# A change to a kernel

A Trainium2 kernel in Tile. Each change is traced through the code before it is run; then its result is given, and at the end why.

## The inputs

From the reference program:

~~~python
kernel_name = 'mk_macaron_d1_jaxref_r8_cac156'
_drawn_inputs = setup_inputs
def setup_inputs(seed: int=0):
    np.random.seed(seed)
    _w = jnp.asarray
    def _L0_attn_setup():
        import jax, jax.numpy as jnp
        import numpy as np
        B, M, D, H, K, V = (4, 256, 128, 16, 64, 64)
        key = jax.random.key(seed)
        ks = jax.random.split(key, 5)
        return {'x': jax.random.normal(ks[0], (B, M, D), dtype=jnp.float32), 'P_q': jax.random.normal(ks[1], (H, D, K), dtype=jnp.float32) * 0.02, 'P_k': jax.random.normal(ks[2], (H, D, K), dtype=jnp.float32) * 0.02, 'P_v': jax.random.normal(ks[3], (H, D, V), dtype=jnp.float32) * 0.02, 'P_o': jax.random.normal(ks[4], (H, D, V), dtype=jnp.float32) * 0.02}
    _L0_attn_in = _L0_attn_setup()
    def _L0_ffn_setup():
        import jax, jax.numpy as jnp
        import numpy as np
        B, S, H = (2, 256, 128)
        E, F, K = (64, 64, 8)
        G, TG = (8, 4)
        SCALE = 2.5
        F_SH = 64
        def _gate(x, gate_w, gate_bias):
            scores = jax.nn.sigmoid(x @ gate_w.T)
            sc = scores + gate_bias[None, :]
            T = x.shape[0]
            group_scores = jax.lax.top_k(sc.reshape(T, G, E // G), 2)[0].sum(-1)
            _, gidx = jax.lax.top_k(group_scores, TG)
            gmask = jnp.zeros((T, G), sc.dtype).at[jnp.arange(T)[:, None], gidx].set(1.0)
            smask = jnp.repeat(gmask, E // G, axis=1)
            masked = jnp.where(smask > 0, sc, -jnp.inf)
            _, tidx = jax.lax.top_k(masked, K)
            tw = jnp.take_along_axis(scores, tidx, axis=1)
            tw = tw / (tw.sum(-1, keepdims=True) + 1e-20)
            return (tidx, tw * SCALE)
        key = jax.random.key(seed)
        ks = jax.random.split(key, 9)
        def w(k, shape, fan_in):
            return jax.random.normal(k, shape, jnp.float32) / np.float32(np.sqrt(fan_in))
        return {'hidden_states': jax.random.normal(ks[0], (B, S, H), jnp.float32), 'gate_w': w(ks[1], (E, H), H), 'gate_bias': jax.random.normal(ks[2], (E,), jnp.float32) * 0.01, 'We_gate': w(ks[3], (E, H, F), H), 'We_up': w(ks[4], (E, H, F), H), 'We_down': w(ks[5], (E, F, H), F), 'Ws_gate': w(ks[6], (H, F_SH), H), 'Ws_up': w(ks[7], (H, F_SH), H), 'Ws_down': w(ks[8], (F_SH, H), F_SH)}
    _L0_ffn_in = _L0_ffn_setup()
    _d = {'L0_attn_x': _L0_attn_in['x'], 'L0_attn_P_q': _L0_attn_in['P_q'], 'L0_attn_P_k': _L0_attn_in['P_k'], 'L0_attn_P_v': _L0_attn_in['P_v'], 'L0_attn_P_o': _L0_attn_in['P_o'], 'L0_ffn_gate_w': _L0_ffn_in['gate_w'], 'L0_ffn_gate_bias': _L0_ffn_in['gate_bias'], 'L0_ffn_We_gate': _L0_ffn_in['We_gate'], 'L0_ffn_We_up': _L0_ffn_in['We_up'], 'L0_ffn_We_down': _L0_ffn_in['We_down'], 'L0_ffn_Ws_gate': _L0_ffn_in['Ws_gate'], 'L0_ffn_Ws_up': _L0_ffn_in['Ws_up'], 'L0_ffn_Ws_down': _L0_ffn_in['Ws_down']}
    _x0 = _d['L0_attn_x']
    _d['L0_attn_x'] = jax.random.normal(jax.random.fold_in(jax.random.key(seed), 1), (16, 256, 128), dtype=_x0.dtype)
    del _x0
    return _d
def setup_inputs(seed=0):
    import zlib
    import numpy as np
    out = dict(_drawn_inputs(seed))
    spreads = {}
    factors = {'L0_attn_P_q': 6.67, 'L0_attn_P_k': 8.0}
    for name, (base, spread) in spreads.items():
        noise = np.random.default_rng([zlib.crc32(name.encode()), seed]).standard_normal(out[name].shape)
        drawn = base * np.exp(spread * noise) if base else spread * noise
        out[name] = jnp.asarray(drawn.astype(out[name].dtype))
    for name, factor in factors.items():
        out[name] = (out[name] * factor).astype(out[name].dtype)
    return out
~~~

## The kernel

This version passes the check below. Parts that the changes do not touch are left out, as marked.

~~~python
from contextlib import ExitStack
import concourse.bass as bass
import concourse.tile as tile
from concourse import mybir
from concourse.bass import ds
from concourse.bass_types import dram_disjoint_views
from concourse.masks import make_identity
from concourse._compat import with_exitstack
F32 = mybir.dt.float32
F16 = mybir.dt.float16
BF16 = mybir.dt.bfloat16
I32 = mybir.dt.int32
AF = mybir.ActivationFunctionType
ALU = mybir.AluOpType
AX = mybir.AxisListType
ENG = mybir.EngineType
PSUM = bass.MemoryType.PSUM
P = 128
D = 128
B = 16
H = 16
NE = 64
G = 8
EPG = 8
# ... lines 25 to 35 stand in the diff
    tc: tile.TileContext,
    x_in: bass.AP,
    P_q: bass.AP,
    P_k: bass.AP,
    P_v: bass.AP,
    P_o: bass.AP,
    gate_w: bass.AP,
    gate_bias: bass.AP,
    We_gate: bass.AP,
    We_up: bass.AP,
    We_down: bass.AP,
    Ws_gate: bass.AP,
    Ws_up: bass.AP,
    Ws_down: bass.AP,
    out: bass.AP,
# ... lines 51 to 56 stand in the diff
    ps = ctx.enter_context(tc.tile_pool(name="ps", bufs=2, space=PSUM))
    def pst(tag, shape, dt=F32, bufs=2):
        return ps.tile(shape, dt, tag=tag, name="ps" + tag, bufs=bufs)
    def psA(shape, dt=F32):
        return pst("A", shape, dt, 2)
    def psB(shape, dt=F32):
        return pst("B", shape, dt, 2)
    def psC(shape, dt=F32):
        return pst("C", shape, dt, 2)
    def psD(shape, dt=F32):
# ... lines 67 to 79 stand in the diff
                if g is None:
                    more = False
# ... lines 82 to 88 stand in the diff
    for q in range(4):
        nc.sync.dma_start(out=X[:, q * 8 : q * 8 + 8, :], in_=xv[:, q * 8 : q * 8 + 8, :])
    idf = const.tile([P, P], F32, name="idf")
# ... lines 92 to 105 stand in the diff
    V.tensor_copy(ones16, onef)
    trf = wk.tile([P, P], F32, tag="xn", name="trf", bufs=3)
    GP.affine_select(trf, onef, pattern=[[1, P]], compare_op=ALU.is_gt, fill=0.0, base=0, channel_multiplier=-1)
    tri16 = const.tile([P, P], F16, name="tri16")
# ... lines 110 to 124 stand in the diff
    def split(dst_h, dst_l, src, scale=WS):
        S.activation(dst_h, src, AF.Copy, scale=scale)
        V.scalar_tensor_tensor(dst_l, src, scale, dst_h, ALU.mult, ALU.subtract)
    gwf = const.tile([NE, D], F32, name="gwf")
    nc.sync.dma_start(out=gwf, in_=gate_w)
    gw = const.tile([P, 2, NE], F16, name="gw")
    pt = psD([P, 512])
    PE.transpose(pt[:, :NE], gwf, idf[:NE, :NE])
    split(gw[:, 0, :], gw[:, 1, :], pt[:, :NE])
    def load_ffn_weights():
        for o, w in ((OG, We_gate), (OU, We_up)):
            wv = w.rearrange("(g e) d f -> d g e f", g=G)
            for g in range(G):
                st = wk.tile([P, 512], F32, tag="yg", name="wst", bufs=2)
                nc.sync.dma_start(out=st.rearrange("p (e f) -> p e f", e=EPG), in_=wv[:, g])
                split(WA[:, g, o : o + 512], WA[:, g, o + 512 : o + 1024], st)
        wv = We_down.rearrange("(g c t) f d -> (t f) g c d", g=G, c=4)
        wv = We_down.rearrange("(g c t) f d -> t f g c d", g=G, c=4)
        for g in range(G):
            st = wk.tile([P, 512], F32, tag="yg", name="wst", bufs=2)
            for t in range(2):
# ... lines 146 to 151 stand in the diff
        nc.sync.dma_start(out=st[0:64, 128:256], in_=Ws_down)
        nc.sync.dma_start(out=st[64:128, 128:256], in_=Ws_down)
        split(wsg[:, 0, :], wsg[:, 1, :], st[:, 0:128])
        split(wsd[:, 0, :], wsd[:, 1, :], st[:, 128:256])
    wsg = const.tile([P, 2, 128], F16, name="wsg")
    wsd = const.tile([P, 2, 128], F16, name="wsd")
    wq = const.tile([P, 2, 1024], F16, name="wq")
    wkk = const.tile([P, 2, 1024], F16, name="wkk")
    wv_ = const.tile([P, 2, 1024], F16, name="wv_")
    wo = const.tile([P, 2, 8, 128], F16, name="wo")
    def load_attn_weights():
        for dst, w, sc in ((wq, P_q, WS), (wkk, P_k, WS), (wv_, P_v, 64.0)):
            wv = w.rearrange("h d k -> d h k")
            for q in range(2):
                st = wk.tile([P, 512], F32, tag="yg", name="wst", bufs=2)
                nc.sync.dma_start(out=st.rearrange("p (h k) -> p h k", h=8), in_=wv[:, q * 8 : q * 8 + 8, :])
                split(dst[:, 0, q * 512 : q * 512 + 512], dst[:, 1, q * 512 : q * 512 + 512], st, sc)
        wv = P_o.rearrange("h d v -> d h v")
        for q in range(2):
            st = wk.tile([P, 512], F32, tag="yg", name="wst", bufs=2)
            nc.sync.dma_start(out=st.rearrange("p (h k) -> p h k", h=8), in_=wv[:, q * 8 : q * 8 + 8, :])
            pt = psD([P, 512])
            for j in range(4):
# ... lines 175 to 186 stand in the diff
        V.tensor_scalar(yi.bitcast(I32), v.bitcast(I32), 1, None, ALU.logical_shift_right)
        V.tensor_scalar(rs.bitcast(I32), yi.bitcast(I32), -1.0, float(0x5F3759DF), ALU.mult, ALU.add)
        for _ in range(3):
            V.tensor_mul(a, rs, rs)
            V.scalar_tensor_tensor(b, a, -0.5, v, ALU.mult, ALU.mult)
            V.scalar_tensor_tensor(rs, b, 1.5, rs, ALU.add, ALU.mult)
        return mv, rs
    def normalize(t, mv, rs, h, l):
        xn = wk.tile([P, D], F32, tag="xn", name="xn", bufs=3)
# ... lines 196 to 209 stand in the diff
            for i in range(4):
                for k in range(2):
                    PE.transpose(pt[:, i, k, :], r16[:, q * 4 + i, k * 128 : k * 128 + 128], id16)
            S.copy(xT, pt)
            pl = psD([P, 4, NE])
            for i in range(4):
# ... lines 216 to 222 stand in the diff
                PE.matmul(pg[:, i, :], xT[:, i, 1, :], wsg[:, 0, :], start=False, stop=False)
                PE.matmul(pg[:, i, :], xT[:, i, 0, :], wsg[:, 1, :], start=False, stop=True)
            s = wk.tile([P, 4, 64], F32, tag="ss", name="ss")
            S.activation(s, pg[:, :, 0:64], AF.Silu, scale=1.0 / WS)
            hm = wk.tile([P, 4, 64], F32, tag="sh", name="sh")
            V.tensor_mul(hm, pg[:, :, 64:128], s)
            ph = psC([P, 2, 128])
            for j in range(2):
                PE.transpose(ph[:, j, :], hm[:, 2 * j : 2 * j + 2, :].rearrange("p a b -> p (a b)"), idf)
            hh = wk.tile([P, 2, 128], F16, tag="shh", name="shh")
            hl = wk.tile([P, 2, 128], F16, tag="shl", name="shl")
            S.copy(hh, ph)
            V.tensor_sub(hl, ph, hh)
            pys = [psB([P, 2, 128]) for _ in range(2)]
            for i in range(4):
                r0 = 64 * (i % 2)
                py = pys[i % 2]
                a, b = hh[r0 : r0 + 64, i // 2, :], hl[r0 : r0 + 64, i // 2, :]
                PE.matmul(py[:, i // 2, :], a, wsd[r0 : r0 + 64, 0, :], start=True, stop=False)
                PE.matmul(py[:, i // 2, :], b, wsd[r0 : r0 + 64, 0, :], start=False, stop=False)
                PE.matmul(py[:, i // 2, :], a, wsd[r0 : r0 + 64, 1, :], start=False, stop=True)
# ... lines 244 to 255 stand in the diff
        V.tensor_tensor(mn, sc[:, :, 0:4], sc[:, :, 4:8], ALU.min)
        mq = rt.tile([P, 4, N, 2], F32, tag="r0", name="mq")
        m2, n2, l2 = mq[:, 0], mq[:, 1], mq[:, 2]
        V.tensor_tensor(m2, mx[:, :, 0:2], mx[:, :, 2:4], ALU.max)
        V.tensor_tensor(n2, mx[:, :, 0:2], mx[:, :, 2:4], ALU.min)
        V.tensor_tensor(l2, mn[:, :, 0:2], mn[:, :, 2:4], ALU.max)
        V.tensor_tensor(l2, l2, n2, ALU.max)
        m1 = rt.tile([P, N], F32, tag="r8", name="m1")
        n1 = rt.tile([P, N], F32, tag="r9", name="n1")
        V.tensor_tensor(m1, m2[:, :, 0], m2[:, :, 1], ALU.max)
        V.tensor_tensor(n1, m2[:, :, 0], m2[:, :, 1], ALU.min)
# ... lines 267 to 301 stand in the diff
            V.tensor_tensor(cum[:, t + 1, :], cum[:, t, :], sel[:, t, :], ALU.add)
        pr = psD([P, (CT + 1) * G])
        PE.matmul(pr[:, : CT * G], ones16, cum[:, :CT, :].rearrange("p t g -> p (t g)"), start=True, stop=False)
        PE.matmul(pr[:, : CT * G], tri16, sel.rearrange("p t g -> p (t g)"), start=False, stop=True)
        PE.matmul(pr[:, CT * G :], ones16, cum[:, CT, :], start=True, stop=True)
# ... lines 307 to 318 stand in the diff
        sl = rt.tile([P, CT, G], F32, tag="r24", name="sl")
        V.tensor_tensor(sl, rank[:, :CT, :], base.unsqueeze(1).to_broadcast([P, CT, G]), ALU.add)
        V.tensor_tensor(sl, sl, sel, ALU.mult)
        s8 = rt.tile([P, CT, G], F32, tag="r25", name="s8")
        for t in range(CT):
# ... lines 324 to 330 stand in the diff
        tgs = rt.tile([P, ST], F32, tag="r27", name="tgs")
        V.tensor_reduce(tgs, tgf, AX.X, ALU.add)
# ... lines 333 to 338 stand in the diff
                    out=XV[c][t * 4 + k],
                    out_offset=bass.IndirectOffsetOnAxis(ap=ix[:, t, k : k + 1], axis=0),
# ... lines 341 to 347 stand in the diff
            _, v = nc.values_load_multi_w_load_instructions(
                gid[0:1, t4 : t4 + 4], engines=[e], min_val=0, max_val=G - 1,
                skip_runtime_bounds_check_because="a group's index by construction")
# ... lines 351 to 424 stand in the diff
                    out=yg[:, k, :],
                    out_offset=None,
# ... lines 427 to 448 stand in the diff
            for i in range(2):
                PE.transpose(pt[:, 2 * k + i, :], xa[:, k, i, :], id16)
        xT = wk.tile([P, 2, 256], F16, tag="xTa", name="xTa")
        S.copy(xT.rearrange("p a b -> p (a b)"), pt.rearrange("p a b -> p (a b)"))
        vh = vones[b % 2]
        vl = wk.tile([P, 2, H, 64], F16, tag="vl", name="vl")
        def values(n, j):
            pv = psE([P, 8, 64])
            pvf = pv.rearrange("p a b -> p (a b)")
            xh, xl = xT[:, 0, n * 128 : n * 128 + 128], xT[:, 1, n * 128 : n * 128 + 128]
            js = slice(j * 512, j * 512 + 512)
            PE.matmul(pvf, xh, wv_[:, 0, js], start=True, stop=False)
# ... lines 461 to 463 left out
            S.copy(a, pv)
            V.tensor_sub(vl[:, n, j * 8 : j * 8 + 8, :], pv, a)
        ob = [wk.tile([P, H, 64], F32, tag="ob", name="ob", bufs=3) for _ in range(2)]
        def heads(hp):
            if hp % 4 == 0:
                for n in range(2):
                    values(n, hp // 4)
            pq = psA([P, 2, 256])
            for k, w in enumerate((wq, wkk)):
                hs = slice(hp * 128, hp * 128 + 128)
                PE.matmul(pq[:, k, :], w[:, 0, hs], xT[:, 0, :], start=True, stop=False)
                PE.matmul(pq[:, k, :], w[:, 0, hs], xT[:, 1, :], start=False, stop=False)
                PE.matmul(pq[:, k, :], w[:, 1, hs], xT[:, 0, :], start=False, stop=True)
            qh = wk.tile([P, 2, 256], F16, tag="hh", name="qh", bufs=3)
            ql = wk.tile([P, 2, 256], F16, tag="hl", name="ql", bufs=3)
# ... lines 479 to 503 stand in the diff
            for j in range(2):
                pT = psC([P, 384])
                for k in range(3):
                    PE.transpose(pT[:, k * 128 : k * 128 + 128], prs[j][:, k * 128 : k * 128 + 128], idf)
                ph = wk.tile([P, 384], F16, tag="ph", name="ph", bufs=4)
                pL = wk.tile([P, 384], F16, tag="pL", name="pL", bufs=4)
                S.copy(ph, pT)
                V.tensor_sub(pL, pT, ph)
                phs.append((ph, pL))
            yield
            po = psD([P, 2, 2, 65])
            for j in range(2):
                h = hp * 2 + j
                ph, pL = phs[j]
                for m in range(2):
                    for n in range(m + 1):
                        cs = slice((m + n) * 128, (m + n) * 128 + 128)
                        PE.matmul(po[:, m, j, :], ph[:, cs], vh[:, n, h, :], start=n == 0, stop=False)
                        PE.matmul(po[:, m, j, 0:64], ph[:, cs], vl[:, n, h, :], start=False, stop=False)
# ... lines 523 to 525 left out
            for m in range(2):
                V.tensor_tensor(ob[m][:, hp * 2 : hp * 2 + 2, :], po[:, m, :, 0:64], rc[:, m].unsqueeze(2).to_broadcast([P, 2, 64]), ALU.mult)
        def project(m):
            obm = ob[m].rearrange("p a b -> p (a b)")
            oh = wk.tile([P, 8, 128], F16, tag="xr", name="oh", bufs=3)
            ol = wk.tile([P, 8, 128], F16, tag="ys", name="ol", bufs=3)
            yield
            yield
            yield
            for q in range(2):
                pt = psC([P, 4, 128])
                for k in range(4):
                    PE.transpose(pt[:, k, :], obm[:, (q * 4 + k) * 128 : (q * 4 + k) * 128 + 128], idf)
                S.copy(oh[:, q * 4 : q * 4 + 4, :], pt)
                V.tensor_sub(ol[:, q * 4 : q * 4 + 4, :], pt, oh[:, q * 4 : q * 4 + 4, :])
            yield
            py = psE([P, 128])
            for k in range(8):
                PE.matmul(py, oh[:, k, :], wo[:, 0, k, :], start=k == 0, stop=False)
                PE.matmul(py, oh[:, k, :], wo[:, 1, k, :], start=False, stop=False)
                PE.matmul(py, ol[:, k, :], wo[:, 0, k, :], start=False, stop=k == 7)
            xs = X[:, 2 * b + m, :]
            V.scalar_tensor_tensor(xs, py, 1.0 / 4096.0, xs, ALU.mult, ALU.add)
        for hp in range(H // 2):
# ... lines 550 to 573 stand in the diff
def kernel(**inputs):
    import numpy as _np
    import concourse.bacc as _bacc
    import concourse.tile as _tile
    from concourse import mybir as _mybir
    from concourse.bass_utils import run_bass_kernel_spmd as _run
    nc = _bacc.Bacc("TRN2", target_bir_lowering=False, num_devices=1)
    arrays, args = {}, []
    for name in _INS:
        a = _np.ascontiguousarray(inputs[name])
        arrays[f"in_{name}_dram"] = a
        args.append(nc.dram_tensor(f"in_{name}_dram", a.shape, _mybir.dt.from_np(a.dtype), kind="ExternalInput").ap())
    for i, (shape, dtype) in enumerate(_OUTS):
        dt = _mybir.dt.from_np(_np.dtype(dtype))
        args.append(nc.dram_tensor(f"out_{i}_dram", shape, dt, kind="ExternalOutput").ap())
# ... lines 589 to 591 left out
    got = tuple(r.results[0][f"out_{i}_dram"] for i in range(len(_OUTS)))
    return got[0]
~~~

## The check

Each version is built for the chip and then run in the instruction-level simulator with its race detector on. The run must end, and the outputs must be finite and agree with the reference within bounds. A version can fail by a data race, a semaphore race, a deadlock, NaN or inf, wrong values, a read of memory that it has not written, or a refusal by the build. The simulator fills memory that was never written with NaN and refuses most reads of bytes that still belong to an earlier tile. Tile gives a tile its slot at its first write; tiles of one tag take their slots in the order in which the code first writes them, while other ready work may be reordered; a deadlock over slots is found when the kernel is built.

## Change 1, to the kernel above

~~~diff
--- before.py
+++ after.py
@@ -25,11 +25,15 @@
 SCALE = 2.5
 EPS = 1e-5
 NT = 32
-NCHUNK = 2
-CT = NT // NCHUNK
-ST = 4 * CT + 7
+CHUNKS = (16, 16)
+NCHUNK = len(CHUNKS)
+START = tuple(sum(CHUNKS[:c]) for c in range(NCHUNK))
+CTM = max(CHUNKS)
+STM = 4 * CTM + 7
 WS = 16.0
 BIG = 1.0e30
+LAG = 4
+RATE = 2
 @with_exitstack
 def kernel_body(
     ctx: ExitStack,
@@ -51,6 +55,7 @@
 ):
     nc = tc.nc
     V, S, PE, GP = nc.vector, nc.scalar, nc.tensor, nc.gpsimd
+    HENG = V
     const = ctx.enter_context(tc.tile_pool(name="const", bufs=1))
     wk = ctx.enter_context(tc.tile_pool(name="wk", bufs=2))
     rt = ctx.enter_context(tc.tile_pool(name="rt", bufs=1))
@@ -67,13 +72,23 @@
         return pst("D", shape, dt, 1)
     def psE(shape, dt=F32):
         return pst("E", shape, dt, 1)
+    bg = []
+    def tick(n=1):
+        while n and bg:
+            if next(bg[0], bg) is bg:
+                bg.pop(0)
+            else:
+                n -= 1
+    def drain():
+        while bg:
+            tick()
     def pipe(items):
         live = []
         items = iter(items)
         more = True
         while more or live:
             for g in list(live):
-                if next(g, self_end) is self_end:
+                if next(g, live) is live:
                     live.remove(g)
             if more:
                 g = next(items, None)
@@ -82,7 +97,7 @@
                 else:
                     next(g)
                     live.append(g)
-    self_end = object()
+            tick()
     X = const.tile([P, NT, D], F32, name="X")
     xv = x_in.rearrange("b (c p) d -> p (b c) d", p=P)
     ov = out.rearrange("b (c p) d -> p (b c) d", p=P)
@@ -92,14 +107,11 @@
     make_identity(nc, idf)
     id16 = const.tile([P, P], F16, name="id16")
     V.tensor_copy(id16, idf)
-    idb = const.tile([P, P], BF16, name="idb")
-    V.tensor_copy(idb, idf)
     zer = wk.tile([P, P], F32, tag="yl", name="zer", bufs=2)
     GP.memset(zer, 0.0)
-    cmf = wk.tile([P, P], F32, tag="xn", name="cmf", bufs=3)
-    GP.affine_select(cmf, zer, pattern=[[-1, P]], compare_op=ALU.is_ge, fill=-BIG, base=0, channel_multiplier=1)
-    cmask = const.tile([P, P], BF16, name="cmask")
-    V.tensor_copy(cmask, cmf)
+    cmask = const.tile([P, 2 * P], F32, name="cmask")
+    GP.memset(cmask[:, :P], 0.0)
+    GP.affine_select(cmask[:, P:], zer, pattern=[[-1, P]], compare_op=ALU.is_ge, fill=-BIG, base=0, channel_multiplier=1)
     onef = wk.tile([P, P], F32, tag="xn", name="onef", bufs=3)
     GP.memset(onef, 1.0)
     ones16 = const.tile([P, P], F16, name="ones16")
@@ -110,15 +122,15 @@
     V.tensor_copy(tri16, trf)
     biasb = const.tile([P, NE], F32, name="biasb")
     nc.sync.dma_start(out=biasb, in_=gate_bias.rearrange("(a e) -> a e", a=1).to_broadcast([P, NE]))
-    th128 = const.tile([P, G, CT], F32, name="th128")
-    GP.iota(th128, pattern=[[0, G], [128, CT]], base=0, channel_multiplier=0, allow_small_or_imprecise_dtypes=True)
-    XS = [nc.dram_tensor(f"xslots{c}", (ST * P, 192), F32, kind="Internal").ap() for c in range(NCHUNK)]
-    YS = [nc.dram_tensor(f"yslots{c}", (ST * P, D), F32, kind="Internal").ap() for c in range(NCHUNK)]
+    th128 = const.tile([P, G, CTM], F32, name="th128")
+    GP.iota(th128, pattern=[[0, G], [128, CTM]], base=0, channel_multiplier=0, allow_small_or_imprecise_dtypes=True)
+    XS = [nc.dram_tensor(f"xslots{c}", ((4 * CHUNKS[c] + 7) * P, 192), F32, kind="Internal").ap() for c in range(NCHUNK)]
+    YS = [nc.dram_tensor(f"yslots{c}", ((4 * CHUNKS[c] + 7) * P, D), F32, kind="Internal").ap() for c in range(NCHUNK)]
     zrow = const.tile([P, 192], F32, name="zrow")
     GP.memset(zrow, 0.0)
     for c in range(NCHUNK):
-        nc.scalar.dma_start(out=XS[c].rearrange("(p a) b -> p a b", p=P), in_=zrow.unsqueeze(1).to_broadcast([P, ST, 192]))
-    XV = {c: dram_disjoint_views(XS[c][:, :], CT * 4) for c in range(NCHUNK)}
+        nc.scalar.dma_start(out=XS[c].rearrange("(p a) b -> p a b", p=P), in_=zrow.unsqueeze(1).to_broadcast([P, 4 * CHUNKS[c] + 7, 192]))
+    XV = {c: dram_disjoint_views(XS[c][:, :], CHUNKS[c] * 4) for c in range(NCHUNK)}
     OG, OU, OD = 0, 1024, 2048
     WA = const.tile([P, G, 3072], F16, name="WA")
     WAd = WA[:, :, OD : OD + 1024].rearrange("p g (c t d) -> p g c t d", c=4, t=2)
@@ -146,6 +158,7 @@
                 nc.sync.dma_start(out=st[t * 64 : t * 64 + 64, :].rearrange("p (c d) -> p c d", c=4), in_=wv[t, :, g])
             st4 = st.rearrange("p (c d) -> p c d", c=4)
             split(WAd[:, g, :, 0, :], WAd[:, g, :, 1, :], st4)
+    def load_shared():
         st = wk.tile([P, 512], F32, tag="yg", name="wst", bufs=2)
         nc.sync.dma_start(out=st[:, 0:64], in_=Ws_gate)
         nc.sync.dma_start(out=st[:, 64:128], in_=Ws_up)
@@ -175,12 +188,12 @@
                 PE.transpose(pt[:, j * 128 : j * 128 + 128], st[:, j * 128 : j * 128 + 128], idf)
             split(wo[:, 0, q * 4 : q * 4 + 4, :].rearrange("p a b -> p (a b)"), wo[:, 1, q * 4 : q * 4 + 4, :].rearrange("p a b -> p (a b)"), pt, 64.0)
     def ln_stats(t0, n, tag):
-        st = wk.tile([P, n, 6], F32, tag=tag + "b", name="bn", bufs=1)
+        st = wk.tile([P, n, 6], F32, tag="lb", name="bn", bufs=1)
         mv = wk.tile([P, n, 2], F32, tag=tag + "m", name="mv", bufs=2)
         for i in range(n):
             V.bn_stats(st[:, i, :], X[:, t0 + i, :])
             V.bn_aggr(mv[:, i, :], st[:, i, :])
-        w = wk.tile([P, 4, n], F32, tag=tag + "w", name="lw", bufs=1)
+        w = wk.tile([P, 4, n], F32, tag="lw", name="lw", bufs=1)
         rs = wk.tile([P, n], F32, tag=tag + "r", name="rs", bufs=2)
         v, yi, a, b = (w[:, k, :] for k in range(4))
         V.tensor_scalar(v, mv[:, :, 1], EPS, None, ALU.add)
@@ -196,14 +209,12 @@
         V.tensor_scalar(xn, X[:, t, :], mv[:, 0:1], rs, ALU.subtract, ALU.mult)
         S.copy(h, xn)
         V.tensor_sub(l, xn, h)
-    def route(c, f):
-        t0 = c * CT
-        rows = rt.tile([P, CT, 192], F32, tag="rows", name="rows", bufs=1)
-        r16 = rows[:, :, 0:128].bitcast(F16)
-        th = rt.tile([P, CT, NE], F32, tag="r0", name="th")
-        mv, rs = ln_stats(t0, CT, "lf")
-        for q in range(CT // 4):
+    def route_part(t0, ho, HT, rows, r16, mv, rs, sel_all):
+        th = rt.tile([P, HT, NE], F32, tag="r0", name="th")
+        for q in range(ho // 4, (ho + HT) // 4):
             for i in range(q * 4, q * 4 + 4):
+                if i % 2 == 0:
+                    yield
                 normalize(t0 + i, mv[:, i, :], rs[:, i : i + 1], r16[:, i, 0:128], r16[:, i, 128:256])
             xT = wk.tile([P, 4, 2, 128], F16, tag="t1", name="xTr", bufs=2)
             pt = psD([P, 4, 2, 128], F16)
@@ -216,7 +227,8 @@
                 PE.matmul(pl[:, i, :], xT[:, i, 0, :], gw[:, 0, :], start=True, stop=False)
                 PE.matmul(pl[:, i, :], xT[:, i, 1, :], gw[:, 0, :], start=False, stop=False)
                 PE.matmul(pl[:, i, :], xT[:, i, 0, :], gw[:, 1, :], start=False, stop=True)
-            S.activation(th[:, q * 4 : q * 4 + 4, :], pl, AF.Tanh, scale=0.5 / WS)
+            S.activation(th[:, q * 4 - ho : q * 4 + 4 - ho, :], pl, AF.Tanh, scale=0.5 / WS)
+            yield
             pg = psA([P, 4, 128])
             for i in range(4):
                 PE.matmul(pg[:, i, :], xT[:, i, 0, :], wsg[:, 0, :], start=True, stop=False)
@@ -244,12 +256,13 @@
             for k in range(2):
                 xs = X[:, t0 + q * 4 + k : t0 + q * 4 + 4 : 2, :]
                 V.scalar_tensor_tensor(xs, pys[k], 0.5 / (WS * WS), xs, ALU.mult, ALU.add)
-        sg = rt.tile([P, CT, NE], F32, tag="r1", name="sg")
+        sg = rt.tile([P, HT, NE], F32, tag="r1", name="sg")
         V.tensor_scalar(sg, th, 0.5, 0.5, ALU.mult, ALU.add)
-        sc = rt.tile([P, CT * G, EPG], F32, tag="r2", name="sc")
-        sc3 = sc.rearrange("p (t g) e -> p t (g e)", t=CT)
-        V.tensor_tensor(sc3, sg, biasb.unsqueeze(1).to_broadcast([P, CT, NE]), ALU.add)
-        N = CT * G
+        sc = rt.tile([P, HT * G, EPG], F32, tag="r2", name="sc")
+        sc3 = sc.rearrange("p (t g) e -> p t (g e)", t=HT)
+        V.tensor_tensor(sc3, sg, biasb.unsqueeze(1).to_broadcast([P, HT, NE]), ALU.add)
+        yield
+        N = HT * G
         mm = rt.tile([P, 2, N, 4], F32, tag="r17", name="mm")
         mx, mn = mm[:, 0], mm[:, 1]
         V.tensor_tensor(mx, sc[:, :, 0:4], sc[:, :, 4:8], ALU.max)
@@ -267,35 +280,51 @@
         l1 = rt.tile([P, N], F32, tag="r10", name="l1")
         V.tensor_tensor(l1, l2[:, :, 0], l2[:, :, 1], ALU.max)
         V.tensor_tensor(l1, l1, n1, ALU.max)
-        gs = rt.tile([P, CT, G], F32, tag="r11", name="gs")
+        gs = rt.tile([P, HT, G], F32, tag="r11", name="gs")
         V.tensor_tensor(gs.rearrange("p t g -> p (t g)"), m1, l1, ALU.add)
-        g8 = rt.tile([P, CT, G], F32, tag="r12", name="g8")
-        for t in range(CT):
+        yield
+        g8 = rt.tile([P, HT, G], F32, tag="r12", name="g8")
+        for t in range(HT):
             V.max(g8[:, t, :], gs[:, t, :])
         V.memset(g8[:, :, 4:8], -2.0 * BIG)
-        gr = rt.tile([P, CT, G], F32, tag="r13", name="gr")
-        for t in range(CT):
+        gr = rt.tile([P, HT, G], F32, tag="r13", name="gr")
+        for t in range(HT):
             V.match_replace(gr[:, t, :], g8[:, t, :], gs[:, t, :], -BIG)
+        yield
         gbig = rt.tile([P, N], F32, tag="r14", name="gbig")
-        sel = rt.tile([P, CT, G], F16, tag="r15", name="sel")
+        sel = sel_all[:, ho : ho + HT, :]
         grf = gr.rearrange("p t g -> p (t g)")
         V.tensor_scalar(sel.rearrange("p t g -> p (t g)"), grf, -0.5 * BIG, None, ALU.is_lt)
         V.tensor_scalar(gbig, sel.rearrange("p t g -> p (t g)"), 2.0 * BIG, -BIG, ALU.mult, ALU.add)
         mk = rt.tile([P, N, EPG], F32, tag="r0", name="mk")
         V.tensor_tensor(mk, sc, gbig.unsqueeze(2).to_broadcast([P, N, EPG]), ALU.min)
-        mk3 = mk.rearrange("p (t g) e -> p t (g e)", t=CT)
-        e8 = rt.tile([P, CT, 8], F32, tag="r16", name="e8")
-        mr = rt.tile([P, CT, NE], F32, tag="r17", name="mr")
-        for t in range(CT):
+        mk3 = mk.rearrange("p (t g) e -> p t (g e)", t=HT)
+        yield
+        e8 = rt.tile([P, HT, 8], F32, tag="r16", name="e8")
+        mr = rt.tile([P, HT, NE], F32, tag="r17", name="mr")
+        for t in range(HT):
             V.max(e8[:, t, :], mk3[:, t, :])
             V.match_replace(mr[:, t, :], e8[:, t, :], mk3[:, t, :], -2.0 * BIG)
+            if t % 4 == 3:
+                yield
+        yield
         V.scalar_tensor_tensor(mr, mr, -1.5 * BIG, sg, ALU.is_lt, ALU.mult)
-        ws = rt.tile([P, CT], F32, tag="r18", name="ws")
+        ws = rt.tile([P, HT], F32, tag="r18", name="ws")
         V.tensor_reduce(ws, mr, AX.X, ALU.add)
         V.tensor_scalar(ws, ws, 1e-20, None, ALU.add)
         V.reciprocal(ws, ws)
         V.tensor_scalar(ws, ws, SCALE, None, ALU.mult)
-        V.tensor_tensor(rows[:, :, 128:192], mr, ws.unsqueeze(2).to_broadcast([P, CT, NE]), ALU.mult)
+        V.tensor_tensor(rows[:, ho : ho + HT, 128:192], mr, ws.unsqueeze(2).to_broadcast([P, HT, NE]), ALU.mult)
+    def route(c, f, res):
+        t0, CT = START[c], CHUNKS[c]
+        ST = 4 * CT + 7
+        rows = rt.tile([P, CT, 192], F32, tag="rows", name="rows", bufs=1)
+        r16 = rows[:, :, 0:128].bitcast(F16)
+        mv, rs = ln_stats(t0, CT, "lf")
+        sel = rt.tile([P, CT, G], F16, tag="r15", name="sel")
+        for ho in range(0, CT, 8):
+            yield from route_part(t0, ho, min(8, CT - ho), rows, r16, mv, rs, sel)
+        yield
         cum = rt.tile([P, CT + 1, G], F16, tag="r19", name="cum")
         V.memset(cum[:, 0, :], 0.0)
         for t in range(CT):
@@ -307,12 +336,13 @@
         rank = rt.tile([P, CT + 1, G], F32, tag="r20", name="rank")
         S.copy(rank.rearrange("p t g -> p (t g)"), pr)
         tg = rt.tile([P, G, CT], F32, tag="r21", name="tg")
-        V.tensor_tensor(tg, rank[:, CT, :].unsqueeze(2).to_broadcast([P, G, CT]), th128, ALU.is_gt)
+        V.tensor_tensor(tg, rank[:, CT, :].unsqueeze(2).to_broadcast([P, G, CT]), th128[:, :, :CT], ALU.is_gt)
         end = rt.tile([P, 4, G], F32, tag="r22", name="end")
         V.tensor_reduce(end[:, 0, :], tg, AX.X, ALU.add)
         for k, d in enumerate((1, 2, 4)):
             V.tensor_copy(end[:, k + 1, :d], end[:, k, :d])
             V.tensor_tensor(end[:, k + 1, d:], end[:, k, d:], end[:, k, : G - d], ALU.add)
+        yield
         base = rt.tile([P, G], F32, tag="r23", name="base")
         V.memset(base[:, 0:1], 1.0)
         V.tensor_scalar(base[:, 1:G], end[:, 3, 0 : G - 1], 128.0, 1.0, ALU.mult, ALU.add)
@@ -324,7 +354,7 @@
             V.max(s8[:, t, :], sl[:, t, :])
         ix = rt.tile([P, CT, 4], I32, tag="ix", name="ix", bufs=2)
         V.tensor_scalar(ix, s8[:, :, 0:4], -1.0, None, ALU.add)
-        iotile = rt.tile([P, ST, G - 1], F32, tag="r17", name="iotile")
+        iotile = rt.tile([P, ST, G - 1], F32, tag="r1", name="iotile")
         GP.iota(iotile, pattern=[[1, ST], [0, G - 1]], base=0, channel_multiplier=0, allow_small_or_imprecise_dtypes=True)
         tgf = rt.tile([P, ST, G - 1], F32, tag="r2", name="tgf")
         V.tensor_tensor(tgf, iotile, end[:, 3, 0 : G - 1].unsqueeze(1).to_broadcast([P, ST, G - 1]), ALU.is_ge)
@@ -333,6 +363,8 @@
         gid = rt.tile([P, ST + 1], I32, tag="gid", name="gid", bufs=2)
         V.memset(gid[:, ST:], 0)
         V.tensor_copy(gid[:, :ST], tgs)
+        res.extend((ix, gid))
+        yield
         for t in range(CT):
             for k in range(4):
                 GP.indirect_dma_start(
@@ -341,7 +373,7 @@
                     in_=rows[:, t, :],
                     in_offset=None,
                 )
-        return ix, gid
+                yield
     def load_ids(gid, t4):
         got = []
         for e in (ENG.PE, ENG.SP):
@@ -351,74 +383,94 @@
             got.append(v)
         return got
     marks = []
-    def experts(c, gid):
+    def experts(c, gid, rate):
+        ST = 4 * CHUNKS[c] + 7
         xsv = XS[c].rearrange("(t p) w -> p t w", p=P)
         ysv = YS[c].rearrange("(t p) w -> p t w", p=P)
-        def item(t4, i, n, gv, xr, cw, ys, mk):
-            g = gv[i]
-            def W(o, w):
-                return WA[:, ds(g, 1), o : o + w].rearrange("p a b -> p (a b)")
+        st = {}
+        def load(t):
+            i = t % 4
+            if i == 0:
+                n = min(4, ST - t)
+                with ExitStack() as es:
+                    if marks:
+                        for m in marks:
+                            es.enter_context(tc.issue_after(m))
+                    gv, gs_ = load_ids(gid, t)
+                xr = wk.tile([P, 4, 128], F32, tag="xr", name="xr", bufs=3)
+                dm = nc.sync.dma_start(out=xr[:, :n, :], in_=xsv[:, t : t + n, 0:128])
+                cw = wk.tile([P, 4, EPG], F32, tag="cw", name="cw", bufs=3)
+                for k in range(n):
+                    nc.sync.dma_start(out=cw[:, k, :], in_=xsv[:, t + k, ds(gs_[k] * EPG + 128, EPG)])
+                ys = wk.tile([P, 4, 128], F32, tag="ys", name="ys", bufs=3)
+                st["blk", t // 4] = (gv, xr, cw, ys)
+                marks[:] = [None, getattr(dm, "ins", dm)]
+            gv, xr, cw, ys = st["blk", t // 4]
             xb = xr[:, i, :].bitcast(F16)
             tp = psD([P, 2, 128], F16)
             for k in range(2):
-                mk[0] = PE.transpose(tp[:, k, :], xb[:, k * 128 : k * 128 + 128], id16)
+                m = PE.transpose(tp[:, k, :], xb[:, k * 128 : k * 128 + 128], id16)
+            if i == 0:
+                marks[0] = getattr(m, "ins", m)
             xT = wk.tile([P, 2, 128], F16, tag="xT", name="xT", bufs=3)
             S.copy(xT, tp)
-            yield
+            st["x", t] = xT
+        def W(t, o, w):
+            return WA[:, ds(st["blk", t // 4][0][t % 4], 1), o : o + w].rearrange("p a b -> p (a b)")
+        def gate_up(t):
+            xT = st.pop(("x", t))
+            cw = st["blk", t // 4][2]
             pg = psA([P, 512])
             pu = psB([P, 512])
             for o, pp in ((OG, pg), (OU, pu)):
-                PE.matmul(pp, xT[:, 0, :], W(o, 512), start=True, stop=False)
-                PE.matmul(pp, xT[:, 0, :], W(o + 512, 512), start=False, stop=False)
-                PE.matmul(pp, xT[:, 1, :], W(o, 512), start=False, stop=True)
+                PE.matmul(pp, xT[:, 0, :], W(t, o, 512), start=True, stop=False)
+                PE.matmul(pp, xT[:, 0, :], W(t, o + 512, 512), start=False, stop=False)
+                PE.matmul(pp, xT[:, 1, :], W(t, o, 512), start=False, stop=True)
             s = wk.tile([P, 512], F32, tag="s", name="s", bufs=3)
             S.activation(s, pg, AF.Silu, scale=1.0 / WS)
             t1 = wk.tile([P, EPG, 64], F32, tag="t1", name="t1", bufs=2)
             V.tensor_mul(t1.rearrange("p a b -> p (a b)"), pu, s)
-            h = wk.tile([P, EPG, 64], F32, tag="h", name="h", bufs=2)
-            V.tensor_tensor(h, t1, cw[:, i, :].unsqueeze(2).to_broadcast([P, EPG, 64]), ALU.mult)
-            hf = h.rearrange("p a b -> p (a b)")
-            yield
-            ph = psC([P, 4, 128])
+            h = wk.tile([P, EPG, 64], F32, tag="h", name="h", bufs=3)
+            HENG.tensor_tensor(h, t1, cw[:, t % 4, :].unsqueeze(2).to_broadcast([P, EPG, 64]), ALU.mult)
+            st["h", t] = h.rearrange("p a b -> p (a b)")
+        def down(t, u):
+            if u >= 0:
+                hh, hl = st.pop(("hT", u))
+                py = psE([P, 256])
+                for k in range(4):
+                    PE.matmul(py, hh[:, k, :], W(u, OD + k * 256, 256), start=k == 0, stop=False)
+            if t < ST:
+                hf = st.pop(("h", t))
+                ph = psC([P, 4, 128])
             for k in range(4):
-                PE.transpose(ph[:, k, :], hf[:, k * 128 : k * 128 + 128], idf)
-            hh = wk.tile([P, 4, 128], F16, tag="hh", name="hh", bufs=3)
-            hl = wk.tile([P, 4, 128], F16, tag="hl", name="hl", bufs=3)
-            S.copy(hh, ph)
-            V.tensor_sub(hl, ph, hh)
-            yield
-            py = psE([P, 256])
-            for k in range(4):
-                PE.matmul(py, hh[:, k, :], W(OD + k * 256, 256), start=k == 0, stop=False)
-            for k in range(4):
-                mk[1] = PE.matmul(py[:, 0:128], hl[:, k, :], W(OD + k * 256, 128), start=False, stop=k == 3)
-            yl = wk.tile([P, 128], F32, tag="yl", name="yl", bufs=2)
-            S.copy(yl, py[:, 128:256])
-            V.tensor_add(ys[:, i, :], py[:, 0:128], yl)
-            if i == n - 1:
-                nc.sync.dma_start(out=ysv[:, t4 : t4 + n, :], in_=ys[:, :n, :])
-        def items():
-            for t4 in range(0, ST, 4):
-                n = min(4, ST - t4)
-                with ExitStack() as es:
-                    if marks:
-                        for m in marks[-1]:
-                            es.enter_context(tc.issue_after(m))
-                    gv, gs_ = load_ids(gid, t4)
-                xr = wk.tile([P, 4, 128], F32, tag="xr", name="xr", bufs=3)
-                dm = nc.sync.dma_start(out=xr[:, :n, :], in_=xsv[:, t4 : t4 + n, 0:128])
-                cw = wk.tile([P, 4, EPG], F32, tag="cw", name="cw", bufs=3)
-                for i in range(n):
-                    nc.sync.dma_start(out=cw[:, i, :], in_=xsv[:, t4 + i, ds(gs_[i] * EPG + 128, EPG)])
-                ys = wk.tile([P, 4, 128], F32, tag="ys", name="ys", bufs=3)
-                mk = [None, None]
-                for i in range(n):
-                    yield item(t4, i, n, gv, xr, cw, ys, mk)
-                    if i == 0:
-                        marks.append([getattr(m, "ins", m) for m in (mk[0], dm)])
-        pipe(items())
+                if t < ST:
+                    PE.transpose(ph[:, k, :], hf[:, k * 128 : k * 128 + 128], idf)
+                if u >= 0:
+                    PE.matmul(py[:, 0:128], hl[:, k, :], W(u, OD + k * 256, 128), start=False, stop=k == 3)
+            if t < ST:
+                hh = wk.tile([P, 4, 128], F16, tag="hh", name="hh", bufs=3)
+                hl = wk.tile([P, 4, 128], F16, tag="hl", name="hl", bufs=3)
+                S.copy(hh, ph)
+                V.tensor_sub(hl, ph, hh)
+                st["hT", t] = (hh, hl)
+            if u >= 0:
+                ys = st["blk", u // 4][3]
+                yl = wk.tile([P, 128], F32, tag="yl", name="yl", bufs=2)
+                S.copy(yl, py[:, 128:256])
+                V.tensor_add(ys[:, u % 4, :], py[:, 0:128], yl)
+                if u % 4 == 3 or u == ST - 1:
+                    t4 = u // 4 * 4
+                    nc.sync.dma_start(out=ysv[:, t4 : u + 1, :], in_=ys[:, : u + 1 - t4, :])
+        for i in range(ST + LAG + 1):
+            if 2 <= i <= ST + 1:
+                gate_up(i - 2)
+            if LAG <= i:
+                down(i - LAG, i - LAG - 1)
+            if i < ST:
+                load(i)
+            tick(rate)
     def combine(c, ix, last):
-        for t in range(CT):
+        for t in range(CHUNKS[c]):
             yg = wk.tile([P, 4, 128], F32, tag="yg", name="yg", bufs=2)
             for k in range(4):
                 GP.indirect_dma_start(
@@ -427,22 +479,23 @@
                     in_=YS[c][:, :],
                     in_offset=bass.IndirectOffsetOnAxis(ap=ix[:, t, k : k + 1], axis=0),
                 )
+                yield
             V.tensor_add(yg[:, 0:2, :], yg[:, 0:2, :], yg[:, 2:4, :])
             V.tensor_add(yg[:, 0, :], yg[:, 0, :], yg[:, 1, :])
-            xs = X[:, c * CT + t, :]
+            xs = X[:, START[c] + t, :]
             V.scalar_tensor_tensor(xs, yg[:, 0, :], 0.5 / (WS * WS), xs, ALU.mult, ALU.add)
             if last:
-                nc.sync.dma_start(out=ov[:, c * CT + t, :], in_=xs)
+                nc.sync.dma_start(out=ov[:, START[c] + t, :], in_=xs)
     vones = []
     for i in range(2):
         vt = const.tile([P, 2, H, 65], F16, name=f"vh{i}")
         V.memset(vt[:, :, :, 64:65], 1.0)
         vones.append(vt)
     QS = 1.0 / (8.0 * WS * WS)
-    def attention(b, mv, rs):
+    def attention(b, q, mv, rs):
         xa = wk.tile([P, 2, 2, 128], F16, tag="xa", name="xa")
         for i in range(2):
-            j = 2 * (b % 4) + i
+            j = 2 * q + i
             normalize(2 * b + i, mv[:, j, :], rs[:, j : j + 1], xa[:, 0, i, :], xa[:, 1, i, :])
         pt = psE([P, 4, 128], F16)
         for k in range(2):
@@ -479,25 +532,26 @@
             S.copy(qh, pq)
             V.tensor_sub(ql, pq, qh)
             yield
+            pls = [psB([P, 384]) for _ in range(2)]
+            for m in range(2):
+                ms, ns = slice(m * 128, m * 128 + 128), slice(0, 128 + m * 128)
+                for n, (qa, ka) in enumerate(((qh, qh), (qh, ql), (ql, qh))):
+                    for j in range(2):
+                        r = slice(64 * j, 64 * j + 64)
+                        o = pls[j][:, 0:128] if m == 0 else pls[j][:, 128:384]
+                        PE.matmul(o, qa[r, 0, ms], ka[r, 1, ns], start=n == 0, stop=n == 2)
             prs = []
             for j in range(2):
-                r = slice(64 * j, 64 * j + 64)
-                pl = psB([P, 384])
+                lg = wk.tile([P, 384], F32, tag="t1", name="lg", bufs=2)
+                nb = wk.tile([P, 2], F32, tag="nb", name="nb", bufs=4)
+                pr = wk.tile([P, 384], F32, tag="s", name="pr", bufs=3)
                 for m in range(2):
-                    o = pl[:, 0:128] if m == 0 else pl[:, 128:384]
-                    ms, ns = slice(m * 128, m * 128 + 128), slice(0, 128 + m * 128)
-                    PE.matmul(o, qh[r, 0, ms], qh[r, 1, ns], start=True, stop=False)
-                    PE.matmul(o, qh[r, 0, ms], ql[r, 1, ns], start=False, stop=False)
-                    PE.matmul(o, ql[r, 0, ms], qh[r, 1, ns], start=False, stop=False)
-                    PE.matmul(pl[:, 2 * m * 128 : 2 * m * 128 + 128], idb, cmask, start=False, stop=True)
-                mx = wk.tile([P, 2], F32, tag="mx", name="mx", bufs=4)
-                V.tensor_reduce(mx[:, 0:1], pl[:, 0:128], AX.X, ALU.max)
-                V.tensor_reduce(mx[:, 1:2], pl[:, 128:384], AX.X, ALU.max)
-                nb = wk.tile([P, 2], F32, tag="nb", name="nb", bufs=4)
-                V.tensor_scalar(nb, mx, -QS, None, ALU.mult)
-                pr = wk.tile([P, 384], F32, tag="s", name="pr", bufs=3)
-                S.activation(pr[:, 0:128], pl[:, 0:128], AF.Exp, bias=nb[:, 0:1], scale=QS)
-                S.activation(pr[:, 128:384], pl[:, 128:384], AF.Exp, bias=nb[:, 1:2], scale=QS)
+                    o = slice(0, 128) if m == 0 else slice(128, 384)
+                    V.tensor_tensor_reduce(
+                        lg[:, o], pls[j][:, o], cmask[:, 128 - m * 128 :], -QS, BIG, ALU.add, ALU.min, nb[:, m : m + 1])
+                for m in range(2):
+                    o = slice(0, 128) if m == 0 else slice(128, 384)
+                    S.activation(pr[:, o], lg[:, o], AF.Exp, bias=nb[:, m : m + 1], scale=-1.0)
                 prs.append(pr)
             yield
             phs = []
@@ -550,24 +604,46 @@
             yield heads(hp)
         for m in range(2):
             yield project(m)
+    last = NCHUNK - 1
+    r1 = [[] for _ in CHUNKS]
+    r2 = [[] for _ in CHUNKS]
+    load_shared()
+    bg.append(route(0, 0, r1[0]))
+    tick(10)
     load_ffn_weights()
-    r1 = [route(c, 0) for c in range(NCHUNK)]
-    load_attn_weights()
+    drain()
     for c in range(NCHUNK):
-        experts(c, r1[c][1])
-        combine(c, r1[c][0], False)
-    r2 = []
+        if c < last:
+            bg.append(route(c + 1, 0, r1[c + 1]))
+        if c > 0:
+            bg.append(combine(c - 1, r1[c - 1][0], False))
+        experts(c, r1[c][1], RATE)
+        if c < last:
+            drain()
+        if c == 0:
+            load_attn_weights()
+    bg.append(combine(last, r1[last][0], False))
     for c in range(NCHUNK):
+        if c > 0:
+            bg.append(route(c - 1, 1, r2[c - 1]))
         def batches():
-            for b in range(c * CT // 2, (c + 1) * CT // 2):
+            b0 = START[c] // 2
+            nb = CHUNKS[c] // 2
+            for b in range(nb):
                 if b % 4 == 0:
-                    lna = ln_stats(2 * b, 8, "la")
-                yield from attention(b, *lna)
+                    lna = ln_stats(START[c] + 2 * b, min(8, CHUNKS[c] - 2 * b), "la")
+                yield from attention(b0 + b, b % 4, *lna)
         pipe(batches())
-        r2.append(route(c, 1))
+        drain()
+    bg.append(route(last, 1, r2[last]))
     for c in range(NCHUNK):
-        experts(c, r2[c][1])
-        combine(c, r2[c][0], True)
+        if c > 0:
+            bg.append(combine(c - 1, r2[c - 1][0], True))
+        experts(c, r2[c][1], RATE)
+        if c == last - 1:
+            drain()
+    bg.append(combine(last, r2[last][0], True))
+    drain()
 _INS = ['L0_attn_x', 'L0_attn_P_q', 'L0_attn_P_k', 'L0_attn_P_v', 'L0_attn_P_o', 'L0_ffn_gate_w', 'L0_ffn_gate_bias',
         'L0_ffn_We_gate', 'L0_ffn_We_up', 'L0_ffn_We_down', 'L0_ffn_Ws_gate', 'L0_ffn_Ws_up', 'L0_ffn_Ws_down']
 _OUTS = [((16, 256, 128), 'float32')]
~~~

### Trace

1. Hunks in order.
- Constants: `CHUNKS=(16,16)`, `START=(0,16)`, `LAG=4`, `RATE=2`; ST stays 4·16+7=71.
- `HENG = V`.
- `bg`, `tick`, `drain`: background generators are advanced between other work; `pipe` ticks once per round.
- `idb` and `cmf` removed; `cmask` becomes F32 [P,256], zeros then the causal mask.
- `th128`, `XS`, `YS`, `XV`: same sizes under new names.
- `load_shared` split off (tag yg, `wsg`, `wsd`).
- `ln_stats`: tags "lb" and "lw" shared, bufs=1.
- `route_part`: halves of 8 tiles with yields; PSUM D, A, C, B; rt tags r0 to r18; `sel` is a view of r15.
- `route`: generator; `iotile` moves to r1; `res.extend((ix, gid))`.
- `experts`: `load`, `gate_up`, `down` in a hand-lagged loop; `h` bufs 3; `tick(rate)`.
- `combine`: a yield per gather.
- `attention`: matmuls interleaved over `pls[0..1]`, `tensor_tensor_reduce`, `lg` on tag t1.
- Driver: new order of all calls.

2. Start of the driver. `load_shared()` writes `wsg` and `wsd` before route 0 reads them. A `yg` tile allocated inside it is fully consumed there. `load_ffn_weights()` is traced before any `experts`, so `WA` is written first. `drain()` runs route 0 to its end, so `r1[0]` holds `(ix, gid)`.

3. c=0: route(1,0) in `bg`, `experts(0, r1[0][1])`, then `drain()` since 0<1, after which `r1[1]` is filled. c=1: `combine(0)` has 16·4=64 yields; `experts` makes 76 trips ·2 = 152 ticks, so it finishes inside. All YS[0] stores were traced in `experts(0)`. `combine(1, False)` is queued after the loop.

4. Attention phase: is X of a tile read before its combine? At c=0 attention touches tiles 0 to 15 while `combine(1)` updates tiles 16 to 31; it has ended by the `drain()` before c=1. At c=1 route(0,1) reads tiles 0 to 15, finished in c=0, while attention works on 16 to 31. After the `drain()` that follows that pipe, `r2[0]` is filled.

5. Last phase: is `r2[c][1]` present when indexed? `bg.append(route(last,1,r2[last]))`; c=0: `experts(0, r2[0][1])` has its list from step 4; `c == last - 1` drains, so `r2[1]` is filled before c=1. `combine(0, True)` runs in `experts(1)`, `combine(1, True)` in the final `drain()`. No empty list is indexed.

6. `ix` and `gid`, bufs=2. Write order: r1[0], r1[1], r2[0], r2[1]. `ix` of r2[0] needs the slot of r1[0], whose last readers (`combine(0)`) were traced in step 3. `ix` of r2[1] needs r1[1], read by `combine(1, False)`, drained in attention c=0. `gid` r2[0] replaces r1[0], r2[1] replaces r1[1], both read earlier. `rows` bufs=1: each route is drained, scatters included, before the next starts.

7. PSUM tiles live across a yield. In `route_part` the yields sit before `normalize`, and after the Tanh that reads `pl`; `pt`, `pl`, `pg`, `ph`, `pys` are each written and read between two yields. In `heads`, `pq`, `pls`, `pT`, `po` likewise. In `experts` the tick comes at the end of a trip, and each PSUM tile is consumed within its function. Banks: A2+B2+C2+D1+E1=8, unchanged.

8. SBUF tags live across a yield. Route's `xT` has `tag="t1"`, bufs=2. It is written by `S.copy(xT, pt)`, then comes the `yield` after the Tanh, then `PE.matmul(pg[:, i, :], xT[:, i, 0, :], wsg[:, 0, :], ...)` reads it. How many t1 tiles are written between?
In `experts`: `tick(2)` per trip and one `t1` per trip in `gate_up`. At most one intervenes, which takes the other slot and is released by `h`. Two slots suffice.
In attention c=1: `pipe` calls `tick()` once per round, so a whole round lies between the yield and the read. That round runs the second stage of one `heads` generator, with `lg = wk.tile([P, 384], F32, tag="t1", name="lg", bufs=2)` twice, j=0 and j=1.

9. Slots for step 8, round r ends with `xT` in slot a. Round r+1: `lg`(j=0) takes slot b; `lg`(j=1) needs a slot while `xT` is still live. Slot b is freed once the two Exp activations of j=0 have read `lg`. Those are traced inside j=0, before `lg`(j=1), and read only `lg` and `nb` of j=0. The scheduler allocates from a free pool of the tag, so `lg`(j=1) waits for slot b and takes it. Neither release needs the `pg` matmuls. Even if `lg`(j=1) waited for `xT`, the `pg` matmuls need `psA`, whose two slots hold `pq` tiles released by the `qh`/`ql` copies, which do not wait on `lg`. No cycle forms; the stage only serialises.

10. Lag loop in `experts`, ST=71, i=0..75. i=0: `load(0)`. i=2: `gate_up(0)`. i=4: `down(0,-1)`, transposes only. i=5: `down(1,0)`. i=74: `down(70,69)`. i=75: `down(71,70)`, t<ST false, `u == ST - 1` stores `ysv[:, 68:71]`. Live counts: `xT` written at i=t, read at t+2 before `load`: two live, bufs 3. `h` written at t+2, read at t+4; `gate_up` precedes `down`, so three live, bufs 3. `hh`/`hl`: the old pair is popped before the names are rebound, and all its matmuls are traced first. `ys` block k is first written at i=4k+5, stored at 4k+8. `cw` block k is read up to i=4k+5; two live of three.

11. `py` accumulation. Bank E: `start=k == 0` only once; the interleaved transposes write `ph` in a C bank, so they clear no written-bits of E. `marks[:] = [None, dm]` gets `marks[0]` in the same `load`, before the next use. Group registers of block k live to i=4k+8, overlapping loads at 4k+4 and 4k+8: up to three blocks, twelve PE values. The register budget is not printed, and the Trainium skill does not say.

12. Attention scores. j=0 and j=1 are row tiles 0 and 64, each in its own tile `pls[j]`, so different banks, as the Trainium skill's page "PSUM — Partial Sum Buffer" requires. Group m=0 ends before m=1 starts; the m=1 start clears bits only, and columns 0:128 keep their data. Mask: m=0 gives `cmask[:, 128:]` (128 wide, causal); m=1 gives `cmask[:, 0:]` (zeros, then causal, 256 wide), matching columns 128:384. One PSUM input, one SBUF input. Read as `(pl+mask)·(-QS)` with a min from BIG: `nb` = −QS·max, and Exp(−lg+nb) = exp(QS·(s−max)). Masked entries give lg≈4.9e26, finite, Exp→0. The argument order of `tensor_tensor_reduce` and its acceptance by the build are not printed.

13. Route halves. `sel` halves ho=0 and 8 cover all 16 tiles before `cum`; `sel_all[:, ho:ho+8, :]` is contiguous, so the merge is legal. r0 order `th`, `mq`, `mk`: `sg` reads `th` first; `mk`'s readers finish before the next `th`. `iotile` on r1 follows the last read of `sg`. `lb` and `lw` tiles are consumed inside `ln_stats`, with no yield. Space: `h` +2 KiB, `cmask` +0.75 KiB, against halved rt tiles.

14. Weighing. No fault was followed to a failure. The riskiest new access is route's `xT` on t1 held across a round with two `lg` tiles; the Exp reads inside `for j in range(2)` close it. Open risks are the new `tensor_tensor_reduce` at build and register pressure. The forecast is a pass, with a build refusal next.

Verdict before the run: it passes the check (chance of passing: 57 in 100).

### Result

The version passed the check.

## Why change 1 passed

A near version read memory that it had not written, or went out of bounds:

~~~text
RuntimeError: Attempt to read data for sbuf tensor wsg_113 (id: 23) accessed memory that's uninitialized
~~~

From that version to this one (the hunks that bear on the fault; 4 others are left out):

~~~diff
--- before.py
+++ after.py
@@ -162,4 +159,5 @@
             st4 = st.rearrange("p (c d) -> p c d", c=4)
             split(WAd[:, g, :, 0, :], WAd[:, g, :, 1, :], st4)
+    def load_shared():
         st = wk.tile([P, 512], F32, tag="yg", name="wst", bufs=2)
         nc.sync.dma_start(out=st[:, 0:64], in_=Ws_gate)
@@ -609,4 +608,5 @@
     r1 = [[] for _ in CHUNKS]
     r2 = [[] for _ in CHUNKS]
+    load_shared()
     bg.append(route(0, 0, r1[0]))
     tick(10)
~~~

The change moves the first routing ahead of the weight load: `bg.append(route(0, 0, r1[0]))`, `tick(10)`, then `load_ffn_weights()`. Tile draws its dependencies in trace order, so a read traced before any write of a tile has no writer to wait on. That rule comes from the code and the message.

Each group of four tiles in `route_part` has three yields: at even `i` twice, then after the Tanh. Ticks 1 to 3 stop at the first group's yields. Tick 4 traces the `pg` matmuls that read `wsg[:, 0, :]` and `wsg[:, 1, :]`, then those reading `wsd`. With `tick(10)`, both groups of the first half do so before `load_ffn_weights()`.

In the near version the two `split` calls into `wsg` and `wsd` were still the tail of `load_ffn_weights`, hence the uninitialized read of `wsg_113`; those `pg` matmuls are the only printed readers of `wsg` traced before that point. The kernel before the change was protected by calling `load_ffn_weights()` before any `route`. Here `def load_shared():` and the call `load_shared()` ahead of `bg.append` restore the order. On a chip the read would likely give the shared expert stale SBUF bytes as weights (not run).

The trace in hindsight. Step 2 decided it: "`load_shared()` writes `wsg` and `wsd` before route 0 reads them". It closed the real risk but did not count the ticks, and step 14 named t1 as riskiest instead.

Step 10 holds: `gate_up(i - 2)` reads its `xT` before `load(i)` writes the next, so at most two are live at a time. Step 11 overcounts in trace order: at i=4k+8 `down` makes the last use of block k before `load` fetches the ids of block k+2, so two blocks overlap, eight PE values, not twelve.

Step 11 left the register budget unprinted, step 12 guessed the argument order of `tensor_tensor_reduce`, and step 9 assumed how slots of t1 are handed out. The result settles the first two for this build, and of the third only that it did no harm: it was accepted, no slot deadlock was found, and the values agree in the simulator. Behaviour on a chip is not run.

To carry over. When a consumer becomes a generator that is advanced ahead of a loader, count the ticks against the yields to see which reads are traced first. Then check that every constant tile they read has its write traced earlier.
